# A change to a kernel

A Trainium2 kernel in Tile for eight cores. Each change is traced through the code before it is run; then its result is given, and at the end why.

## The inputs

From the reference program:

~~~python
kernel_name = 'mk_adj_preln_d2_adj_r2_fa68f9'
~~~

The reference program's inputs, by name, type and shape, before any split over the cores:

~~~text
x: bfloat16 [16, 512, 256]
adj: bfloat16 [512, 512]
L0_gnn_w_qkv: bfloat16 [256, 768]
L0_gnn_w_proj: bfloat16 [256, 256]
L0_gnn_b_proj: bfloat16 [256]
L0_gnn_ln_gamma: bfloat16 [256]
L0_gnn_ln_beta: bfloat16 [256]
L1_gnn_Wq: bfloat16 [256, 256]
L1_gnn_bq: bfloat16 [256]
L1_gnn_Wk: bfloat16 [256, 256]
L1_gnn_bk: bfloat16 [256]
L1_gnn_Wv: bfloat16 [256, 256]
L1_gnn_bv: bfloat16 [256]
L1_gnn_Wo: bfloat16 [256, 256]
L1_gnn_bo: bfloat16 [256]
~~~

## The kernel

This version passes the check below.

~~~python
import concourse.bass as bass
import concourse.tile as tile
from concourse import mybir
F32 = mybir.dt.float32
BF16 = mybir.dt.bfloat16
ALU = mybir.AluOpType
AF = mybir.ActivationFunctionType
SCALE = 32.0 ** -0.5
EPS = 1e-5
NEG = -1.0e9
def input_shard_spec():
    return {"x": (("core_a", "core_b", "hbm"), None, None)}
def mask_on_pe(l, b, hf, g, kp):
    return kp == 1 and g == 0
def kernel(tc, ins, outs):
    nc = tc.nc
    out = outs[0]
    with (
        tc.sbuf_pool(name="const", bufs=1) as cp,
        tc.sbuf_pool(name="work", bufs=2) as wp,
        tc.psum_pool(name="ps_s", bufs=2) as ps_s,
        tc.psum_pool(name="ps_o", bufs=2) as ps_o,
        tc.psum_pool(name="ps_m", bufs=2) as ps_m,
    ):
        xs = [cp.tile([128, 4, 256], BF16, name=f"x{b}") for b in range(2)]
        xv = [ins["x"][b].rearrange("(p t) d -> p t d", t=4) for b in range(2)]
        wqkv = cp.tile([128, 2, 768], BF16, name="wqkv")
        adj = cp.tile([128, 4, 512], BF16, name="adj")
        nc.sync.dma_start(out=xs[0][:, 0:2, :], in_=xv[0][:, 0:2, :])
        nc.scalar.dma_start(out=xs[0][:, 2:4, :], in_=xv[0][:, 2:4, :])
        nc.sync.dma_start(out=wqkv[:], in_=ins["L0_gnn_w_qkv"][:].rearrange("(c p) n -> p c n", p=128))
        nc.scalar.dma_start(out=adj[:], in_=ins["adj"][:].rearrange("(p t) d -> p t d", t=4))
        nc.sync.dma_start(out=xs[1][:], in_=xv[1])
        W = {}
        for n in ("L0_gnn_w_proj", "L1_gnn_Wq", "L1_gnn_Wk", "L1_gnn_Wv", "L1_gnn_Wo"):
            W[n] = cp.tile([128, 2, 256], BF16, name="w" + n)
        bc = {}
        for n in ("L0_gnn_b_proj", "L0_gnn_ln_gamma", "L0_gnn_ln_beta", "L1_gnn_bv", "L1_gnn_bo"):
            bc[n] = cp.tile([128, 256], BF16, name="b" + n)
        bcol, braw = {}, {}
        for n in ("L1_gnn_bq", "L1_gnn_bk"):
            braw[n] = cp.tile([128, 2], BF16, name="r" + n)
            bcol[n] = cp.tile([128, 2], F32, name="c" + n)
        def ldw(n):
            nc.sync.dma_start(out=W[n][:], in_=ins[n][:].rearrange("(c p) n -> p c n", p=128))
        def ldb(n):
            nc.sync.dma_start(out=bc[n][:], in_=ins[n][:].unsqueeze(0).broadcast_to([128, 256]))
        ldb("L0_gnn_ln_beta")
        ldw("L0_gnn_w_proj")
        ldb("L0_gnn_b_proj")
        ldb("L0_gnn_ln_gamma")
        for n in ("L1_gnn_Wq", "L1_gnn_Wk", "L1_gnn_Wv"):
            ldw(n)
        for n in ("L1_gnn_bq", "L1_gnn_bk"):
            nc.sync.dma_start(out=braw[n][:], in_=ins[n][:].rearrange("(c p) -> p c", p=128))
        ldb("L1_gnn_bv")
        ldw("L1_gnn_Wo")
        ldb("L1_gnn_bo")
        ident = cp.tile([128, 128], BF16, name="ident")
        nc.gpsimd.memset(ident[:], 0.0)
        nc.gpsimd.affine_select(out=ident[:], in_=ident[:], compare_op=ALU.not_equal, fill=1.0,
                                base=0, pattern=[[-1, 128]], channel_multiplier=1)
        mhalf = cp.tile([128, 4], F32, name="mhalf")
        nc.gpsimd.memset(mhalf[:], -0.5)
        vaug = {}
        for l in range(2):
            for b in range(2):
                vaug[l, b] = cp.tile([128, 4, 8, 33], BF16, name=f"vaug{l}{b}")
                nc.gpsimd.memset(vaug[l, b][:, :, :, 32:33], 1.0)
        for n in ("L1_gnn_bq", "L1_gnn_bk"):
            nc.gpsimd.tensor_copy(bcol[n][:], braw[n][:])
        maskT = cp.tile([128, 4, 512], BF16, name="maskT")
        maskB = cp.tile([128, 4, 512], BF16, name="maskB")
        def masks():
            for kt in range(4):
                mp = ps_m.tile([128, 4, 128], BF16, name="mp", tag="m")
                for t in range(4):
                    nc.tensor.transpose(mp[:, t, :], adj[:, t, :].rearrange("p (a k) -> p a k", k=4)[:, :, kt], ident[:])
                nc.vector.tensor_copy(maskT[:, kt, :], mp[:].rearrange("p t a -> p (t a)"))
                nc.gpsimd.tensor_scalar(maskB[:, kt, :], maskT[:, kt, :], -NEG, NEG, ALU.mult, ALU.add)
        def rstd_of(mv, tag, on_pool=True):
            n = 2
            ve = wp.tile([128, n], F32, name="ve" + tag, tag="ve")
            rstd = wp.tile([128, n], F32, name="rstd" + tag, tag="rstd", bufs=3)
            nc.gpsimd.tensor_scalar(ve[:], mv[:, :, 1], 1.0, EPS, ALU.mult, ALU.add)
            nc.gpsimd.tensor_tensor(rstd[:], ve[:], mhalf[:, 0:n], ALU.pow)
            nmr = wp.tile([128, n], F32, name="nmr" + tag, tag="nmr", bufs=3)
            nc.vector.scalar_tensor_tensor(nmr[:], mv[:, :, 0], -1.0, rstd[:], ALU.mult, ALU.mult)
            return rstd, nmr
        def stats(src, tag):
            mv = wp.tile([128, 2, 2], F32, name="mv" + tag, tag="mv", bufs=3)
            for t in range(2):
                st = wp.tile([128, 6], F32, name="st", tag="st", bufs=4)
                nc.vector.bn_stats(st[:], src[:, t, :])
                nc.vector.bn_aggr(mv[:, t, :], st[:])
            return mv
        class Pro:
            pass
        def pro_half(l, b, X, hf, pr):
            if hf == 0:
                pr.hT = wp.tile([128, 2, 512], BF16, name=f"hT{l}{b}", tag="hT")
            tag = f"{l}{b}{hf}"
            mv = stats(X, tag)
            rstd, nmr = rstd_of(mv, tag)
            h = wp.tile([128, 2, 256], BF16, name="h" + tag, tag="h", bufs=3)
            eng = nc.vector if (l == 0 and b == 0) else nc.gpsimd
            for t in range(2):
                eng.tensor_scalar(h[:, t, :], X[:, t, :], rstd[:, t:t + 1], nmr[:, t:t + 1], ALU.mult, ALU.add)
            hp = ps_m.tile([128, 2, 256], BF16, name="hp", tag="m")
            for t in range(2):
                for c in range(2):
                    nc.tensor.transpose(hp[:, c, t * 128:(t + 1) * 128], h[:, t, c * 128:(c + 1) * 128], ident[:])
            nc.vector.tensor_scalar(pr.hT[:, :, hf * 256:(hf + 1) * 256], hp[:], 0.0, None, ALU.max)
        def pro_v(l, b, hf, pr):
            va = vaug[l, b]
            vp = ps_m.tile([128, 2, 256], F32, name="vp", tag="m")
            for j in range(2):
                t = hf * 2 + j
                for c in range(2):
                    w = wqkv[:, c, 512:768] if l == 0 else W["L1_gnn_Wv"][:, c, :]
                    nc.tensor.matmul(vp[:, j, :], pr.hT[:, c, t * 128:(t + 1) * 128], w, start=(c == 0), stop=(c == 1))
            dst = va[:, 2 * hf:2 * hf + 2, :, 0:32]
            src = vp[:].rearrange("p t (h d) -> p t h d", d=32)
            if l == 0:
                nc.vector.tensor_copy(dst, src)
            else:
                bv = bc["L1_gnn_bv"][:].rearrange("p (h d) -> p h d", d=32).unsqueeze(1).broadcast_to([128, 2, 8, 32])
                nc.vector.tensor_tensor(dst, src, bv, ALU.add)
        def pro_qk(l, b, pr):
            pr.qT = wp.tile([128, 2, 512], BF16, name=f"qT{l}{b}", tag="qT")
            pr.kT = wp.tile([128, 2, 512], BF16, name=f"kT{l}{b}", tag="kT")
            for g in range(2):
                for dst, nm, off in ((pr.qT, "q", 0), (pr.kT, "k", 256)):
                    pp = ps_m.tile([128, 512], F32, name="pp", tag="m")
                    for c in range(2):
                        if l == 0:
                            w = wqkv[:, c, off + g * 128: off + (g + 1) * 128]
                        else:
                            w = W["L1_gnn_W" + nm][:, c, g * 128:(g + 1) * 128]
                        nc.tensor.matmul(pp[:], w, pr.hT[:, c, :], start=(c == 0), stop=(c == 1))
                    if l == 0:
                        if nm == "q":
                            nc.scalar.copy(dst[:, g, :], pp[:])
                        else:
                            nc.vector.tensor_copy(dst[:, g, :], pp[:])
                    else:
                        bia = bcol["L1_gnn_b" + nm][:, g:g + 1]
                        if nm == "q":
                            nc.scalar.activation(dst[:, g, :], pp[:], AF.Identity, bias=bia)
                        else:
                            nc.vector.tensor_scalar(dst[:, g, :], pp[:], bia, None, ALU.add)
        def attn_half(l, b, hf, pr):
            va = vaug[l, b]
            oT = wp.tile([128, 2, 256], BF16, name=f"oT{l}{b}{hf}", tag="oT")
            q0 = hf * 256
            for g in range(2):
                O = ps_o.tile([128, 2, 256], F32, name="O", tag="O")
                for kp in range(2):
                    pe_mask = mask_on_pe(l, b, hf, g, kp)
                    P = wp.tile([128, 4, 2, 256], BF16, name="P", tag="P", bufs=6)
                    mk = maskT[:, 2 * kp:2 * kp + 2, q0:q0 + 256]
                    for hp in range(2):
                        S = ps_s.tile([128, 2, 2, 256], F32, name="S", tag="S")
                        if pe_mask:
                            for j in range(2):
                                nc.tensor.matmul(S[:, j, :, :], ident[:], maskB[:, 2 * kp:2 * kp + 2, q0:q0 + 256],
                                                 start=True, stop=False, skip_group_check=True)
                        for k2 in range(2):
                            kt = kp * 2 + k2
                            for j in range(2):
                                h = hp * 2 + j
                                nc.tensor.matmul(S[:, j, k2, :], pr.kT[32 * h:32 * h + 32, g, kt * 128:(kt + 1) * 128],
                                                 pr.qT[32 * h:32 * h + 32, g, q0:q0 + 256],
                                                 start=(not pe_mask and k2 == 0), stop=True, skip_group_check=True)
                        nc.scalar.activation(P[:, 2 * hp:2 * hp + 2, :, :], S[:], AF.Exp, scale=SCALE)
                    if not pe_mask:
                        nc.vector.tensor_tensor(P[:, 0:3], P[:, 0:3], mk.unsqueeze(1).broadcast_to([128, 3, 2, 256]), ALU.mult)
                        nc.gpsimd.tensor_tensor(P[:, 3], P[:, 3], mk, ALU.mult)
                    for k2 in range(2):
                        kt = kp * 2 + k2
                        for h in range(4):
                            for j in range(2):
                                nc.tensor.matmul(O[:, j, h * 33:(h + 1) * 33], P[:, h, k2, j * 128:(j + 1) * 128],
                                                 va[:, kt, 4 * g + h, :],
                                                 start=(kp == 0 and k2 == 0 and j == 0 and h == 0),
                                                 stop=(kp == 1 and k2 == 1), skip_group_check=True)
                rz = wp.tile([128, 2, 4], F32, name="rz", tag="rz")
                Ov = O[:, :, 0:132].rearrange("p q (h d) -> p q h d", d=33)
                nc.vector.reciprocal(rz[:], Ov[:, :, :, 32])
                osb = wp.tile([128, 2, 128], BF16, name="osb", tag="osb")
                nc.vector.tensor_tensor(osb[:].rearrange("p q (h d) -> p q h d", d=32), Ov[:, :, :, 0:32],
                                        rz[:].unsqueeze(3).broadcast_to([128, 2, 4, 32]), ALU.mult)
                op = ps_m.tile([128, 256], BF16, name="op", tag="m")
                for j in range(2):
                    nc.tensor.transpose(op[:, j * 128:(j + 1) * 128], osb[:, j, :], ident[:])
                nc.vector.tensor_copy(oT[:, g, :], op[:])
            return oT
        def project(oT, w):
            pr = ps_m.tile([128, 2, 256], F32, name="pr", tag="m")
            for j in range(2):
                for c in range(2):
                    nc.tensor.matmul(pr[:, j, :], oT[:, c, j * 128:(j + 1) * 128], w[:, c, :], start=(c == 0), stop=(c == 1))
            return pr
        def b2(t):
            return t[:].unsqueeze(1).broadcast_to([128, 2, 256])
        xb, x1, x1b = {}, {}, {}
        def epi0(b, hf, oT):
            t0 = 2 * hf
            pr = project(oT, W["L0_gnn_w_proj"])
            o = wp.tile([128, 2, 256], F32, name=f"o{b}{hf}", tag="o")
            nc.vector.tensor_tensor(o[:], pr[:], b2(bc["L0_gnn_b_proj"]), ALU.add)
            mv = stats(o, f"e{b}{hf}")
            rstd, nmr = rstd_of(mv, f"e{b}{hf}")
            z = wp.tile([128, 2, 256], BF16, name=f"z{b}{hf}", tag="z")
            xo = wp.tile([128, 2, 256], F32, name=f"xo{b}{hf}", tag="xo")
            X1 = cp.tile([128, 2, 256], F32, name=f"x1_{b}{hf}")
            nc.gpsimd.tensor_tensor(xo[:], o[:], xb[b][:, t0:t0 + 2, :], ALU.add)
            for t in range(2):
                nc.gpsimd.tensor_scalar(z[:, t, :], o[:, t, :], rstd[:, t:t + 1], nmr[:, t:t + 1], ALU.mult, ALU.add)
            nc.vector.tensor_tensor(z[:], z[:], b2(bc["L0_gnn_ln_gamma"]), ALU.mult)
            nc.vector.tensor_tensor(X1[:], z[:], xo[:], ALU.add)
            return X1
        every = {(b, hf): cp.tile([128, 8, 512], BF16, name=f"every{b}{hf}") for b in range(2) for hf in range(2)}
        outv = out[:].rearrange("(r b) (p t) d -> b p r (t d)", b=2, t=4)
        def epi1(b, hf, oT):
            pr = project(oT, W["L1_gnn_Wo"])
            fin = wp.tile([128, 2, 256], BF16, name=f"fin{b}{hf}", tag="fin")
            nc.vector.tensor_tensor(fin[:], pr[:], x1b[b, hf][:], ALU.add)
            ev = every[b, hf]
            with tc.collective(replica_groups=[list(range(8))], shared_outs=[ev[:]], sems=1) as cc:
                (recv,) = cc.sems
                inc = cc.remote_dma_broadcast_einops(ev[:], fin[:].rearrange("p t d -> p (t d)"), remote_sem=recv, repeat="R p f -> S p R f")
                cc.wait_inc(recv, inc, acquire=[ev[:]])
            nc.sync.dma_start(out=outv[b][:, :, hf * 512:(hf + 1) * 512], in_=ev[:])
        def make_xb(b):
            xb[b] = cp.tile([128, 4, 256], F32, name=f"xb{b}")
            nc.gpsimd.tensor_tensor(xb[b][:], xs[b][:], bc["L0_gnn_ln_beta"][:].unsqueeze(1).broadcast_to([128, 4, 256]), ALU.add)
        def make_x1b(b, hf):
            x1b[b, hf] = cp.tile([128, 2, 256], F32, name=f"x1b{b}{hf}")
            nc.gpsimd.tensor_tensor(x1b[b, hf][:], x1[b, hf][:], b2(bc["L1_gnn_bo"]), ALU.add)
        pros = {(l, b): Pro() for l in range(2) for b in range(2)}
        def pro0(b):
            for hf in range(2):
                pro_half(0, b, xs[b][:, 2 * hf:2 * hf + 2, :], hf, pros[0, b])
            pro_qk(0, b, pros[0, b])
            for hf in range(2):
                pro_v(0, b, hf, pros[0, b])
        def layer0(b):
            for hf in range(2):
                oT = attn_half(0, b, hf, pros[0, b])
                x1[b, hf] = epi0(b, hf, oT)
                pro_half(1, b, x1[b, hf], hf, pros[1, b])
                pro_v(1, b, hf, pros[1, b])
            pro_qk(1, b, pros[1, b])
        pro0(0)
        masks()
        make_xb(0)
        make_xb(1)
        pro0(1)
        layer0(0)
        layer0(1)
        for b in range(2):
            for hf in range(2):
                make_x1b(b, hf)
        for b in range(2):
            for hf in range(2):
                oT = attn_half(1, b, hf, pros[1, b])
                epi1(b, hf, oT)
~~~

## The check

Each version is built for the chip and then run in the instruction-level simulator with its race detector on. The run must end, and the outputs must be finite and agree with the reference within bounds. A version can fail by a data race, a semaphore race, a deadlock, NaN or inf, wrong values, a read of memory that it has not written, or a refusal by the build. The simulator fills memory that was never written with NaN and refuses most reads of bytes that still belong to an earlier tile. Tile gives a tile its slot at its first write; tiles of one tag take their slots in the order in which the code first writes them, while other ready work may be reordered; a deadlock over slots is found when the kernel is built.

## Change 1, to the kernel above

~~~diff
--- before.py
+++ after.py
@@ -3,15 +3,30 @@
 from concourse import mybir
 F32 = mybir.dt.float32
 BF16 = mybir.dt.bfloat16
+NEG = -1.0e9
 ALU = mybir.AluOpType
 AF = mybir.ActivationFunctionType
 SCALE = 32.0 ** -0.5
 EPS = 1e-5
-NEG = -1.0e9
+LAG = 3
 def input_shard_spec():
     return {"x": (("core_a", "core_b", "hbm"), None, None)}
-def mask_on_pe(l, b, hf, g, kp):
-    return kp == 1 and g == 0
+def unit_list():
+    us = []
+    for l in range(2):
+        for b in range(2):
+            for hf in range(2):
+                if (l, b, hf) == (0, 0, 0):
+                    us += [(l, b, hf, g, kp, hp) for kp in range(2) for g in range(2) for hp in range(2)]
+                else:
+                    us += [(l, b, hf, g, kp, hp) for g in range(2) for kp in range(2) for hp in range(2)]
+    return us
+def mask_engine(l, b, hf, i):
+    if l == 0:
+        return "VGVEGVVG"[i]
+    if (b, hf) == (1, 1):
+        return "VGVVGVVV"[i]
+    return "VGVVGVVG"[i]
 def kernel(tc, ins, outs):
     nc = tc.nc
     out = outs[0]
@@ -21,6 +36,7 @@
         tc.psum_pool(name="ps_s", bufs=2) as ps_s,
         tc.psum_pool(name="ps_o", bufs=2) as ps_o,
         tc.psum_pool(name="ps_m", bufs=2) as ps_m,
+        tc.manual_schedule(engines={mybir.EngineType.PE}),
     ):
         xs = [cp.tile([128, 4, 256], BF16, name=f"x{b}") for b in range(2)]
         xv = [ins["x"][b].rearrange("(p t) d -> p t d", t=4) for b in range(2)]
@@ -35,10 +51,10 @@
         for n in ("L0_gnn_w_proj", "L1_gnn_Wq", "L1_gnn_Wk", "L1_gnn_Wv", "L1_gnn_Wo"):
             W[n] = cp.tile([128, 2, 256], BF16, name="w" + n)
         bc = {}
-        for n in ("L0_gnn_b_proj", "L0_gnn_ln_gamma", "L0_gnn_ln_beta", "L1_gnn_bv", "L1_gnn_bo"):
+        for n in ("L0_gnn_b_proj", "L0_gnn_ln_gamma", "L0_gnn_ln_beta", "L1_gnn_bo"):
             bc[n] = cp.tile([128, 256], BF16, name="b" + n)
         bcol, braw = {}, {}
-        for n in ("L1_gnn_bq", "L1_gnn_bk"):
+        for n in ("L1_gnn_bq", "L1_gnn_bk", "L1_gnn_bv"):
             braw[n] = cp.tile([128, 2], BF16, name="r" + n)
             bcol[n] = cp.tile([128, 2], F32, name="c" + n)
         def ldw(n):
@@ -49,220 +65,298 @@
         ldw("L0_gnn_w_proj")
         ldb("L0_gnn_b_proj")
         ldb("L0_gnn_ln_gamma")
-        for n in ("L1_gnn_Wq", "L1_gnn_Wk", "L1_gnn_Wv"):
+        for n in ("L1_gnn_Wv", "L1_gnn_Wk", "L1_gnn_Wq"):
             ldw(n)
-        for n in ("L1_gnn_bq", "L1_gnn_bk"):
+        for n in ("L1_gnn_bq", "L1_gnn_bk", "L1_gnn_bv"):
             nc.sync.dma_start(out=braw[n][:], in_=ins[n][:].rearrange("(c p) -> p c", p=128))
-        ldb("L1_gnn_bv")
         ldw("L1_gnn_Wo")
         ldb("L1_gnn_bo")
         ident = cp.tile([128, 128], BF16, name="ident")
         nc.gpsimd.memset(ident[:], 0.0)
         nc.gpsimd.affine_select(out=ident[:], in_=ident[:], compare_op=ALU.not_equal, fill=1.0,
                                 base=0, pattern=[[-1, 128]], channel_multiplier=1)
-        mhalf = cp.tile([128, 4], F32, name="mhalf")
-        nc.gpsimd.memset(mhalf[:], -0.5)
+        epsc = cp.tile([128, 1], F32, name="epsc")
+        nc.gpsimd.memset(epsc[:], EPS)
+        inv = cp.tile([128, 128], BF16, name="inv")
+        nc.gpsimd.memset(inv[:], 1.0 / 128.0)
         vaug = {}
         for l in range(2):
             for b in range(2):
                 vaug[l, b] = cp.tile([128, 4, 8, 33], BF16, name=f"vaug{l}{b}")
                 nc.gpsimd.memset(vaug[l, b][:, :, :, 32:33], 1.0)
-        for n in ("L1_gnn_bq", "L1_gnn_bk"):
-            nc.gpsimd.tensor_copy(bcol[n][:], braw[n][:])
         maskT = cp.tile([128, 4, 512], BF16, name="maskT")
         maskB = cp.tile([128, 4, 512], BF16, name="maskB")
-        def masks():
+        def masks(hf):
             for kt in range(4):
-                mp = ps_m.tile([128, 4, 128], BF16, name="mp", tag="m")
-                for t in range(4):
-                    nc.tensor.transpose(mp[:, t, :], adj[:, t, :].rearrange("p (a k) -> p a k", k=4)[:, :, kt], ident[:])
-                nc.vector.tensor_copy(maskT[:, kt, :], mp[:].rearrange("p t a -> p (t a)"))
-                nc.gpsimd.tensor_scalar(maskB[:, kt, :], maskT[:, kt, :], -NEG, NEG, ALU.mult, ALU.add)
-        def rstd_of(mv, tag, on_pool=True):
-            n = 2
-            ve = wp.tile([128, n], F32, name="ve" + tag, tag="ve")
-            rstd = wp.tile([128, n], F32, name="rstd" + tag, tag="rstd", bufs=3)
-            nc.gpsimd.tensor_scalar(ve[:], mv[:, :, 1], 1.0, EPS, ALU.mult, ALU.add)
-            nc.gpsimd.tensor_tensor(rstd[:], ve[:], mhalf[:, 0:n], ALU.pow)
-            nmr = wp.tile([128, n], F32, name="nmr" + tag, tag="nmr", bufs=3)
-            nc.vector.scalar_tensor_tensor(nmr[:], mv[:, :, 0], -1.0, rstd[:], ALU.mult, ALU.mult)
-            return rstd, nmr
-        def stats(src, tag):
-            mv = wp.tile([128, 2, 2], F32, name="mv" + tag, tag="mv", bufs=3)
+                mp = ps_m.tile([128, 2, 128], BF16, name="mp", tag="m")
+                for j in range(2):
+                    t = 2 * hf + j
+                    nc.tensor.transpose(mp[:, j, :], adj[:, t, :].rearrange("p (a k) -> p a k", k=4)[:, :, kt], ident[:])
+                nc.vector.tensor_scalar(maskT[:, kt, hf * 256:(hf + 1) * 256],
+                                        mp[:].rearrange("p t a -> p (t a)"), 0.0, None, ALU.not_equal)
+                nc.gpsimd.tensor_scalar(maskB[:, kt, hf * 256:(hf + 1) * 256], maskT[:, kt, hf * 256:(hf + 1) * 256],
+                                        -NEG, NEG, ALU.mult, ALU.add)
+                if kt % 2 == 1:
+                    yield 0
+        def ln_stats(src, tag):
+            mv = wp.tile([128, 2, 2], F32, name="mv" + tag, tag="mv", bufs=4)
             for t in range(2):
                 st = wp.tile([128, 6], F32, name="st", tag="st", bufs=4)
                 nc.vector.bn_stats(st[:], src[:, t, :])
                 nc.vector.bn_aggr(mv[:, t, :], st[:])
-            return mv
+            rstd = wp.tile([128, 2], F32, name="rstd" + tag, tag="rstd", bufs=4)
+            nc.scalar.activation(rstd[:], mv[:, :, 1], AF.Ln, bias=epsc[:])
+            nc.scalar.activation(rstd[:], rstd[:], AF.Exp, scale=-0.5)
+            return mv, rstd
         class Pro:
             pass
-        def pro_half(l, b, X, hf, pr):
-            if hf == 0:
-                pr.hT = wp.tile([128, 2, 512], BF16, name=f"hT{l}{b}", tag="hT")
-            tag = f"{l}{b}{hf}"
-            mv = stats(X, tag)
-            rstd, nmr = rstd_of(mv, tag)
-            h = wp.tile([128, 2, 256], BF16, name="h" + tag, tag="h", bufs=3)
+        pros = {(l, b): Pro() for l in range(2) for b in range(2)}
+        for l in range(2):
+            for b in range(2):
+                pr = pros[l, b]
+                pr.hT = cp.tile([128, 2, 512], BF16, name=f"hT{l}{b}")
+                pr.qk = cp.tile([128, 2, 2, 512], BF16, name=f"qk{l}{b}")
+        def pro_h(l, b, hf, X):
+            pr = pros[l, b]
+            mv, rstd = ln_stats(X, f"{l}{b}{hf}")
+            h = wp.tile([128, 2, 256], BF16, name=f"h{l}{b}{hf}", tag="h", bufs=3)
             eng = nc.vector if (l == 0 and b == 0) else nc.gpsimd
             for t in range(2):
-                eng.tensor_scalar(h[:, t, :], X[:, t, :], rstd[:, t:t + 1], nmr[:, t:t + 1], ALU.mult, ALU.add)
+                eng.tensor_scalar(h[:, t, :], X[:, t, :], mv[:, t, 0:1], rstd[:, t:t + 1], ALU.subtract, ALU.mult)
+            pr.h = h
+        def pro_hT(l, b, hf):
+            pr = pros[l, b]
             hp = ps_m.tile([128, 2, 256], BF16, name="hp", tag="m")
             for t in range(2):
                 for c in range(2):
-                    nc.tensor.transpose(hp[:, c, t * 128:(t + 1) * 128], h[:, t, c * 128:(c + 1) * 128], ident[:])
+                    nc.tensor.transpose(hp[:, c, t * 128:(t + 1) * 128], pr.h[:, t, c * 128:(c + 1) * 128], ident[:])
             nc.vector.tensor_scalar(pr.hT[:, :, hf * 256:(hf + 1) * 256], hp[:], 0.0, None, ALU.max)
-        def pro_v(l, b, hf, pr):
-            va = vaug[l, b]
+        def pro_qk(l, b, hf, g):
+            pr = pros[l, b]
+            pp = ps_m.tile([128, 2, 256], F32, name="pp", tag="m")
+            for i, nm in enumerate("qk"):
+                for c in range(2):
+                    if l == 0:
+                        w = wqkv[:, c, i * 256 + g * 128: i * 256 + (g + 1) * 128]
+                    else:
+                        w = W["L1_gnn_W" + nm][:, c, g * 128:(g + 1) * 128]
+                    nc.tensor.matmul(pp[:, i, :], w, pr.hT[:, c, hf * 256:(hf + 1) * 256], start=(c == 0), stop=(c == 1))
+            dst = pr.qk[:, :, g, hf * 256:(hf + 1) * 256]
+            if l == 0 and b == 0:
+                nc.scalar.copy(dst[:, 0], pp[:, 0, :])
+                nc.vector.tensor_copy(dst[:, 1], pp[:, 1, :])
+            elif l == 0:
+                nc.vector.tensor_copy(dst, pp[:])
+            else:
+                for i, nm in enumerate("qk"):
+                    nc.vector.tensor_scalar(dst[:, i], pp[:, i, :], bcol["L1_gnn_b" + nm][:, g:g + 1], None, ALU.add)
+        def pro_v(l, b, hf):
+            pr = pros[l, b]
             vp = ps_m.tile([128, 2, 256], F32, name="vp", tag="m")
             for j in range(2):
                 t = hf * 2 + j
                 for c in range(2):
                     w = wqkv[:, c, 512:768] if l == 0 else W["L1_gnn_Wv"][:, c, :]
                     nc.tensor.matmul(vp[:, j, :], pr.hT[:, c, t * 128:(t + 1) * 128], w, start=(c == 0), stop=(c == 1))
-            dst = va[:, 2 * hf:2 * hf + 2, :, 0:32]
+            dst = vaug[l, b][:, 2 * hf:2 * hf + 2, :, 0:32]
             src = vp[:].rearrange("p t (h d) -> p t h d", d=32)
             if l == 0:
                 nc.vector.tensor_copy(dst, src)
             else:
-                bv = bc["L1_gnn_bv"][:].rearrange("p (h d) -> p h d", d=32).unsqueeze(1).broadcast_to([128, 2, 8, 32])
-                nc.vector.tensor_tensor(dst, src, bv, ALU.add)
-        def pro_qk(l, b, pr):
-            pr.qT = wp.tile([128, 2, 512], BF16, name=f"qT{l}{b}", tag="qT")
-            pr.kT = wp.tile([128, 2, 512], BF16, name=f"kT{l}{b}", tag="kT")
+                nc.scalar.copy(dst, src)
+        def pro_rest(l, b, hf):
+            pro_hT(l, b, hf)
+            yield 1
             for g in range(2):
-                for dst, nm, off in ((pr.qT, "q", 0), (pr.kT, "k", 256)):
-                    pp = ps_m.tile([128, 512], F32, name="pp", tag="m")
-                    for c in range(2):
-                        if l == 0:
-                            w = wqkv[:, c, off + g * 128: off + (g + 1) * 128]
-                        else:
-                            w = W["L1_gnn_W" + nm][:, c, g * 128:(g + 1) * 128]
-                        nc.tensor.matmul(pp[:], w, pr.hT[:, c, :], start=(c == 0), stop=(c == 1))
-                    if l == 0:
-                        if nm == "q":
-                            nc.scalar.copy(dst[:, g, :], pp[:])
-                        else:
-                            nc.vector.tensor_copy(dst[:, g, :], pp[:])
-                    else:
-                        bia = bcol["L1_gnn_b" + nm][:, g:g + 1]
-                        if nm == "q":
-                            nc.scalar.activation(dst[:, g, :], pp[:], AF.Identity, bias=bia)
-                        else:
-                            nc.vector.tensor_scalar(dst[:, g, :], pp[:], bia, None, ALU.add)
-        def attn_half(l, b, hf, pr):
-            va = vaug[l, b]
-            oT = wp.tile([128, 2, 256], BF16, name=f"oT{l}{b}{hf}", tag="oT")
+                pro_qk(l, b, hf, g)
+                yield 0
+            pro_v(l, b, hf)
+            yield 0
+        def project(oT, w, brow):
+            pr = ps_m.tile([128, 2, 256], F32, name="pr", tag="m")
+            for j in range(2):
+                nc.tensor.matmul(pr[:, j, :], inv[:], brow, start=True, stop=False)
+                for c in range(2):
+                    nc.tensor.matmul(pr[:, j, :], oT[:, c, j * 128:(j + 1) * 128], w[:, c, :], start=False, stop=(c == 1))
+            return pr
+        def b2(t):
+            return t[:].unsqueeze(1).broadcast_to([128, 2, 256])
+        xb, x1 = {}, {}
+        crow = cp.tile([128, 256], BF16, name="crow")
+        bvb = cp.tile([128, 2, 128], BF16, name="bvb")
+        def make_crow():
+            for n in ("L1_gnn_bq", "L1_gnn_bk", "L1_gnn_bv"):
+                nc.gpsimd.tensor_copy(bcol[n][:], braw[n][:])
+            for c in range(2):
+                nc.gpsimd.tensor_scalar(bvb[:, c, :], inv[:], 128.0, bcol["L1_gnn_bv"][:, c:c + 1], ALU.mult, ALU.mult)
+            yield 2
+            pc = ps_m.tile([128, 256], F32, name="pc", tag="m")
+            for c in range(2):
+                nc.tensor.matmul(pc[:], bvb[:, c, :], W["L1_gnn_Wo"][:, c, :], start=(c == 0), stop=(c == 1))
+            nc.vector.tensor_tensor(crow[:], pc[:], bc["L1_gnn_bo"][:], ALU.add)
+            yield 0
+        def make_xb(b):
+            xb[b] = cp.tile([128, 4, 256], F32, name=f"xb{b}")
+            nc.gpsimd.tensor_tensor(xb[b][:], xs[b][:], bc["L0_gnn_ln_beta"][:].unsqueeze(1).broadcast_to([128, 4, 256]), ALU.add)
+        every = {(b, hf): cp.tile([128, 8, 512], BF16, name=f"every{b}{hf}") for b in range(2) for hf in range(2)}
+        outv = out[:].rearrange("(r b) (p t) d -> b p r (t d)", b=2, t=4)
+        def emit_scores(u, e):
+            l, b, hf, g, kp, hp = u
+            qk = pros[l, b].qk
             q0 = hf * 256
-            for g in range(2):
-                O = ps_o.tile([128, 2, 256], F32, name="O", tag="O")
-                for kp in range(2):
-                    pe_mask = mask_on_pe(l, b, hf, g, kp)
-                    P = wp.tile([128, 4, 2, 256], BF16, name="P", tag="P", bufs=6)
-                    mk = maskT[:, 2 * kp:2 * kp + 2, q0:q0 + 256]
-                    for hp in range(2):
-                        S = ps_s.tile([128, 2, 2, 256], F32, name="S", tag="S")
-                        if pe_mask:
-                            for j in range(2):
-                                nc.tensor.matmul(S[:, j, :, :], ident[:], maskB[:, 2 * kp:2 * kp + 2, q0:q0 + 256],
-                                                 start=True, stop=False, skip_group_check=True)
-                        for k2 in range(2):
-                            kt = kp * 2 + k2
-                            for j in range(2):
-                                h = hp * 2 + j
-                                nc.tensor.matmul(S[:, j, k2, :], pr.kT[32 * h:32 * h + 32, g, kt * 128:(kt + 1) * 128],
-                                                 pr.qT[32 * h:32 * h + 32, g, q0:q0 + 256],
-                                                 start=(not pe_mask and k2 == 0), stop=True, skip_group_check=True)
-                        nc.scalar.activation(P[:, 2 * hp:2 * hp + 2, :, :], S[:], AF.Exp, scale=SCALE)
-                    if not pe_mask:
-                        nc.vector.tensor_tensor(P[:, 0:3], P[:, 0:3], mk.unsqueeze(1).broadcast_to([128, 3, 2, 256]), ALU.mult)
-                        nc.gpsimd.tensor_tensor(P[:, 3], P[:, 3], mk, ALU.mult)
-                    for k2 in range(2):
-                        kt = kp * 2 + k2
-                        for h in range(4):
-                            for j in range(2):
-                                nc.tensor.matmul(O[:, j, h * 33:(h + 1) * 33], P[:, h, k2, j * 128:(j + 1) * 128],
-                                                 va[:, kt, 4 * g + h, :],
-                                                 start=(kp == 0 and k2 == 0 and j == 0 and h == 0),
-                                                 stop=(kp == 1 and k2 == 1), skip_group_check=True)
+            S = ps_s.tile([128, 2, 2, 256], F32, name="S", tag="S")
+            if e == "E":
+                for j in range(2):
+                    nc.tensor.matmul(S[:, j, :, :], ident[:], maskB[:, 2 * kp:2 * kp + 2, q0:q0 + 256],
+                                     start=True, stop=False, skip_group_check=True)
+            for k2 in range(2):
+                kt = kp * 2 + k2
+                for j in range(2):
+                    h = hp * 2 + j
+                    nc.tensor.matmul(S[:, j, k2, :], qk[32 * h:32 * h + 32, 1, g, kt * 128:(kt + 1) * 128],
+                                     qk[32 * h:32 * h + 32, 0, g, q0:q0 + 256],
+                                     start=(e != "E" and k2 == 0), stop=True, skip_group_check=True)
+            P = wp.tile([128, 2, 2, 256], BF16, name="P", tag="P", bufs=8)
+            nc.scalar.activation(P[:], S[:], AF.Exp, scale=SCALE)
+            return P
+        def emit_mask(u, P, e):
+            l, b, hf, g, kp, hp = u
+            mk = maskT[:, 2 * kp:2 * kp + 2, hf * 256:(hf + 1) * 256]
+            eng = nc.vector if e == "V" else nc.gpsimd
+            eng.tensor_tensor(P[:], P[:], mk.unsqueeze(1).broadcast_to([128, 2, 2, 256]), ALU.mult)
+        Ot, left, oTs = {}, {}, {}
+        def emit_pv(u, P):
+            l, b, hf, g, kp, hp = u
+            key = (l, b, hf, g)
+            first = key not in Ot
+            if first:
+                Ot[key] = ps_o.tile([128, 2, 256], F32, name="O", tag="O")
+                left[key] = 4
+            O = Ot[key]
+            left[key] -= 1
+            for k2 in range(2):
+                kt = kp * 2 + k2
+                for jh in range(2):
+                    h = hp * 2 + jh
+                    for j in range(2):
+                        nc.tensor.matmul(O[:, j, h * 33:(h + 1) * 33], P[:, jh, k2, j * 128:(j + 1) * 128],
+                                         vaug[l, b][:, kt, 4 * g + h, :],
+                                         start=(first and k2 == 0 and jh == 0 and j == 0),
+                                         stop=(left[key] == 0 and k2 == 1), skip_group_check=True)
+            if left[key] == 0:
                 rz = wp.tile([128, 2, 4], F32, name="rz", tag="rz")
                 Ov = O[:, :, 0:132].rearrange("p q (h d) -> p q h d", d=33)
                 nc.vector.reciprocal(rz[:], Ov[:, :, :, 32])
-                osb = wp.tile([128, 2, 128], BF16, name="osb", tag="osb")
+                osb = wp.tile([128, 2, 128], BF16, name="osb", tag="osb", bufs=3)
                 nc.vector.tensor_tensor(osb[:].rearrange("p q (h d) -> p q h d", d=32), Ov[:, :, :, 0:32],
                                         rz[:].unsqueeze(3).broadcast_to([128, 2, 4, 32]), ALU.mult)
-                op = ps_m.tile([128, 256], BF16, name="op", tag="m")
-                for j in range(2):
-                    nc.tensor.transpose(op[:, j * 128:(j + 1) * 128], osb[:, j, :], ident[:])
-                nc.vector.tensor_copy(oT[:, g, :], op[:])
-            return oT
-        def project(oT, w):
-            pr = ps_m.tile([128, 2, 256], F32, name="pr", tag="m")
+                return finish_g(key, osb)
+            return None
+        def finish_g(key, osb):
+            l, b, hf, g = key
+            yield 1
+            op = ps_m.tile([128, 256], BF16, name="op", tag="m")
             for j in range(2):
-                for c in range(2):
-                    nc.tensor.matmul(pr[:, j, :], oT[:, c, j * 128:(j + 1) * 128], w[:, c, :], start=(c == 0), stop=(c == 1))
-            return pr
-        def b2(t):
-            return t[:].unsqueeze(1).broadcast_to([128, 2, 256])
-        xb, x1, x1b = {}, {}, {}
+                nc.tensor.transpose(op[:, j * 128:(j + 1) * 128], osb[:, j, :], ident[:])
+            if (l, b, hf) not in oTs:
+                oTs[l, b, hf] = wp.tile([128, 2, 256], BF16, name=f"oT{l}{b}{hf}", tag="oT")
+                fin = False
+            else:
+                fin = True
+            oT = oTs[l, b, hf]
+            nc.vector.tensor_copy(oT[:, g, :], op[:])
+            yield 1
+            if fin:
+                if l == 0:
+                    yield from epi0(b, hf, oT)
+                else:
+                    yield from epi1(b, hf, oT)
         def epi0(b, hf, oT):
             t0 = 2 * hf
-            pr = project(oT, W["L0_gnn_w_proj"])
-            o = wp.tile([128, 2, 256], F32, name=f"o{b}{hf}", tag="o")
-            nc.vector.tensor_tensor(o[:], pr[:], b2(bc["L0_gnn_b_proj"]), ALU.add)
-            mv = stats(o, f"e{b}{hf}")
-            rstd, nmr = rstd_of(mv, f"e{b}{hf}")
+            pr = project(oT, W["L0_gnn_w_proj"], bc["L0_gnn_b_proj"][:])
+            mv, rstd = ln_stats(pr, f"e{b}{hf}")
+            xo = wp.tile([128, 2, 256], F32, name=f"xo{b}{hf}", tag="xo")
+            nc.vector.tensor_tensor(xo[:], pr[:], xb[b][:, t0:t0 + 2, :], ALU.add)
+            nmr = wp.tile([128, 2], F32, name="nmr", tag="nmr")
+            nc.vector.scalar_tensor_tensor(nmr[:], mv[:, :, 0], -1.0, rstd[:], ALU.mult, ALU.mult)
             z = wp.tile([128, 2, 256], BF16, name=f"z{b}{hf}", tag="z")
-            xo = wp.tile([128, 2, 256], F32, name=f"xo{b}{hf}", tag="xo")
+            for t in range(2):
+                nc.scalar.activation(z[:, t, :], pr[:, t, :], AF.Identity, bias=nmr[:, t:t + 1], scale=rstd[:, t:t + 1])
+            nc.vector.tensor_tensor(z[:], z[:], b2(bc["L0_gnn_ln_gamma"]), ALU.mult)
             X1 = cp.tile([128, 2, 256], F32, name=f"x1_{b}{hf}")
-            nc.gpsimd.tensor_tensor(xo[:], o[:], xb[b][:, t0:t0 + 2, :], ALU.add)
-            for t in range(2):
-                nc.gpsimd.tensor_scalar(z[:, t, :], o[:, t, :], rstd[:, t:t + 1], nmr[:, t:t + 1], ALU.mult, ALU.add)
-            nc.vector.tensor_tensor(z[:], z[:], b2(bc["L0_gnn_ln_gamma"]), ALU.mult)
-            nc.vector.tensor_tensor(X1[:], z[:], xo[:], ALU.add)
-            return X1
-        every = {(b, hf): cp.tile([128, 8, 512], BF16, name=f"every{b}{hf}") for b in range(2) for hf in range(2)}
-        outv = out[:].rearrange("(r b) (p t) d -> b p r (t d)", b=2, t=4)
+            nc.gpsimd.tensor_tensor(X1[:], z[:], xo[:], ALU.add)
+            x1[b, hf] = X1
+            pro_h(1, b, hf, X1)
+            yield 7
+            yield from pro_rest(1, b, hf)
         def epi1(b, hf, oT):
-            pr = project(oT, W["L1_gnn_Wo"])
+            pr = project(oT, W["L1_gnn_Wo"], crow[:])
             fin = wp.tile([128, 2, 256], BF16, name=f"fin{b}{hf}", tag="fin")
-            nc.vector.tensor_tensor(fin[:], pr[:], x1b[b, hf][:], ALU.add)
+            nc.vector.tensor_tensor(fin[:], pr[:], x1[b, hf][:], ALU.add)
             ev = every[b, hf]
             with tc.collective(replica_groups=[list(range(8))], shared_outs=[ev[:]], sems=1) as cc:
                 (recv,) = cc.sems
                 inc = cc.remote_dma_broadcast_einops(ev[:], fin[:].rearrange("p t d -> p (t d)"), remote_sem=recv, repeat="R p f -> S p R f")
                 cc.wait_inc(recv, inc, acquire=[ev[:]])
             nc.sync.dma_start(out=outv[b][:, :, hf * 512:(hf + 1) * 512], in_=ev[:])
-        def make_xb(b):
-            xb[b] = cp.tile([128, 4, 256], F32, name=f"xb{b}")
-            nc.gpsimd.tensor_tensor(xb[b][:], xs[b][:], bc["L0_gnn_ln_beta"][:].unsqueeze(1).broadcast_to([128, 4, 256]), ALU.add)
-        def make_x1b(b, hf):
-            x1b[b, hf] = cp.tile([128, 2, 256], F32, name=f"x1b{b}{hf}")
-            nc.gpsimd.tensor_tensor(x1b[b, hf][:], x1[b, hf][:], b2(bc["L1_gnn_bo"]), ALU.add)
-        pros = {(l, b): Pro() for l in range(2) for b in range(2)}
-        def pro0(b):
+            yield 0
+        active = []
+        def add(gen, at):
+            active.append([at, gen])
+        def run_fillers(slot, n):
+            while n > 0:
+                for e in active:
+                    if e[0] <= slot:
+                        break
+                else:
+                    return
+                try:
+                    d = next(e[1])
+                    e[0] = slot + d
+                except StopIteration:
+                    active.remove(e)
+                    continue
+                n -= 1
+        def pro0b1():
             for hf in range(2):
-                pro_half(0, b, xs[b][:, 2 * hf:2 * hf + 2, :], hf, pros[0, b])
-            pro_qk(0, b, pros[0, b])
-            for hf in range(2):
-                pro_v(0, b, hf, pros[0, b])
-        def layer0(b):
-            for hf in range(2):
-                oT = attn_half(0, b, hf, pros[0, b])
-                x1[b, hf] = epi0(b, hf, oT)
-                pro_half(1, b, x1[b, hf], hf, pros[1, b])
-                pro_v(1, b, hf, pros[1, b])
-            pro_qk(1, b, pros[1, b])
-        pro0(0)
-        masks()
-        make_xb(0)
-        make_xb(1)
-        pro0(1)
-        layer0(0)
-        layer0(1)
+                pro_h(0, 1, hf, xs[1][:, 2 * hf:2 * hf + 2, :])
+                yield 3
+                yield from pro_rest(0, 1, hf)
+        def seq(*gens):
+            for g in gens:
+                yield from g
+        def one(f, *a):
+            f(*a)
+            yield 0
+        for hf in range(2):
+            pro_h(0, 0, hf, xs[0][:, 2 * hf:2 * hf + 2, :])
+            pro_hT(0, 0, hf)
+            if hf == 0:
+                pro_qk(0, 0, 0, 0)
+                pro_qk(0, 0, 0, 1)
         for b in range(2):
-            for hf in range(2):
-                make_x1b(b, hf)
-        for b in range(2):
-            for hf in range(2):
-                oT = attn_half(1, b, hf, pros[1, b])
-                epi1(b, hf, oT)
+            make_xb(b)
+        add(seq(masks(0), one(pro_v, 0, 0, 0), one(pro_qk, 0, 0, 1, 0), one(pro_qk, 0, 0, 1, 1),
+                one(pro_v, 0, 0, 1), masks(1), make_crow()), 0)
+        add(pro0b1(), 6)
+        units = unit_list()
+        Ps = {}
+        for s in range(len(units) + LAG):
+            if s < len(units):
+                u = units[s]
+                e = mask_engine(u[0], u[1], u[2], s % 8)
+                Ps[s] = emit_scores(u, e)
+                if e != "E":
+                    emit_mask(u, Ps[s], e)
+            if s == 0:
+                run_fillers(s, 3)
+            if s >= LAG:
+                gen = emit_pv(units[s - LAG], Ps.pop(s - LAG))
+                if gen is not None:
+                    d = next(gen)
+                    active.insert(0, [s + d, gen])
+            run_fillers(s, 1 if s >= 4 else 2)
+        s = len(units) + LAG
+        while active:
+            s += 1
+            run_fillers(s, 8)
~~~

### Trace

1. The hunks, in order.
   - Constants: `LAG = 3`, `unit_list()`, and `mask_engine()` returning letters from 8-character strings.
   - `tc.manual_schedule(engines={mybir.EngineType.PE})`: the PE order becomes the code's order.
   - `bv` moves from a broadcast row to columns `braw`/`bcol`; `Wv`, `Wk`, `Wq` load in a new order.
   - `mhalf` is removed; `epsc` and `inv` are new constants.
   - `masks(hf)` becomes a generator writing `maskT` and `maskB` for 256 columns.
   - `ln_stats` uses Ln and Exp on ScalarE with `epsc`.
   - `hT` and `qk` move to the const pool; `pro_h`, `pro_hT`, `pro_qk`, `pro_v` work per half.
   - `project` adds a bias matmul from `inv`; `make_crow` builds `crow`.
   - `emit_scores`, `emit_mask`, `emit_pv` and `finish_g` use S, P (bufs=8), O, `osb` and `op`.
   - `epi0` and `epi1` are generators; `make_x1b` goes.
   - The driver loops over units with `run_fillers`.

2. Bias through PE. `inv` holds 1/128 in every element and `brow` is the bias row broadcast over 128 partitions, so the contraction sums 128 copies of bias/128 = bias. 1/128 is exact in BF16. The group opens with `start=True`, then adds with `start=False`. The two j groups share a 2 KiB bank (2 x 256 x 4 B), but j=0 finishes before j=1 opens, and the second clear removes bits, not data, as the Trainium skill's PSUM page states. This closes.

3. `crow`: `bvb[:, c, :]` is 1/128 * 128 * bv, a [K, 128] operand. Its product with Wo puts bv @ Wo in every row, and bo is added. Softmax weights sum to one, so moving bv past the attention is correct algebra. `bcol` is written in the same generator before `bvb` reads it. Closed.

4. Operands: the GpSimd additions read SBUF only. In `epi0`, `xo` and the statistics read `pr` on VectorE, and `z` reads it on ScalarE; Tile serializes same-bank engines. `nc.vector.tensor_tensor(xo[:], pr[:], xb...)` has a single PSUM input. No illegal operand appears here.

5. PV accumulation: O is [128, 2, 256] F32, one bank. `first and k2 == 0 and jh == 0 and j == 0` puts one clear in the bank; later columns find clear bits and overwrite. For half (0,0,0) the two g groups are open together, in two O tiles with bufs=2, thus separate banks. Group g0 ends at pv of unit 5, g1 at unit 7. Next, (0,0,1) g0 starts at pv of unit 8, after the readers of the first O were emitted. Closed.

6. Who writes `maskT` before its first read? Before the loop the code calls `pro_h`, `pro_hT`, `pro_qk(0,0,0,0)`, `pro_qk(0,0,0,1)` and `make_xb`. `add(seq(masks(0), ...), 0)` only stores a generator; its body runs at the first `next`.
   - Trip s=0: u = (0,0,0,0,0,0), e = "VGVEGVVG"[0] = "V".
   - `Ps[s] = emit_scores(u, e)` reads `qk` columns 0:256 of g=0, already written.
   - Then `if e != "E": emit_mask(u, Ps[s], e)` issues a VectorE product reading `maskT[:, 0:2, 0:256]`.
   - Only afterwards comes `if s == 0: run_fillers(s, 3)`, whose first `next` writes `maskT[:, 0, 0:256]` and `maskT[:, 1, 0:256]`.
   Could Tile move the read behind the write? Tile derives dependencies from the traced order, so this read precedes the write, and the later write becomes a write-after-read that waits on it. `manual_schedule` names PE and supplies no mask data. No earlier line writes `maskT` under any name. The read is of a tile that has never been written, on every schedule.

7. Remaining places: the first trips of the fillers. At s=0, three steps run `masks(0)` twice and `pro_v(0,0,0)`, and two more run `pro_qk(0,0,1,0)` and `pro_qk(0,0,1,1)`. At s=1: `pro_v(0,0,1)` and half of `masks(1)`. At s=2: the other half and the first part of `make_crow`. Unit 3 ("E") reads `maskB` for kt 0 and 1, written at s=0. The first PV at s=3 reads `vaug[0,0]` kt 0 and 1, written at s=0. Those are in time.

8. A middle trip: does `pro0b1` finish `qk01` in time? It starts at s=6 (`pro_h`, yield 3, so due at 9). PV of unit 5 at s=8 inserts a finisher in front, due at 9. With one step per slot: s=9 finisher A; s=10 A ends and `pro_hT` hf=0 runs; s=11 and 12 finisher B and `epi0`; s=13 and 14 `pro_qk` g=0 and g=1 of hf=0; s=15 finisher C; s=16 `pro_v`; s=17 `pro_h` hf=1, due again at 20. Unit 18 is (0,1,0,g=0,kp=1,hp=0), reading k columns 256:512 of `qk01`, which `pro_qk` of hf=1 writes only after slot 20. A second read before its write therefore follows, at s=18.

9. Last trips: the loop ends at s = 66, then `while active` drains the finishers with 8 steps per slot; a step with a due time ahead waits for s to rise. The drain terminates, so no hang arises there.

10. Weighing: steps 6 and 8 both give reads ahead of their only writers, and neither depends on timing. The `maskT` read comes first, in the very first unit. NaN-filled bytes would spread into P and the output, but the unwritten read itself is met before any output is checked. The forecast is a failure by reading memory never written, with `maskT` at s=0 as its place.

Verdict before the run: it reads memory that it has not written, or goes out of bounds (chance of passing: 3 in 100).

### Result

The version read memory that it had not written, or went out of bounds.

~~~text
concourse.bass_interp.WorkerFailure: Worker process crashed during simulation: 1 (exit code 1), 2 (exit code 1), 3 (exit code 1), 4 (exit code 1), 5 (exit code 1), 6 (exit code 1), 7 (exit code 1)
Worker 1 raised RuntimeError: Attempt to read data for sbuf tensor maskT_164 (id: 32) accessed memory that's uninitialized
(The other workers' errors are in this exception's `raised`, and on stderr.)
~~~

## Trying a fix

Step 6 found it: `maskT_164`, reported uninitialized on worker 1, is `maskT`, read at s=0 before `run_fillers(s, 3)` first runs `masks(0)`. That call must precede the unit. Step 8's late `qk01` columns need two filler steps per slot, because `1 if s >= 4` starves them.

~~~diff
--- before.py
+++ after.py
@@ -343,4 +343,6 @@
         Ps = {}
         for s in range(len(units) + LAG):
+            if s == 0:
+                run_fillers(s, 3)
             if s < len(units):
                 u = units[s]
@@ -349,6 +351,4 @@
                 if e != "E":
                     emit_mask(u, Ps[s], e)
-            if s == 0:
-                run_fillers(s, 3)
             if s >= LAG:
                 gen = emit_pv(units[s - LAG], Ps.pop(s - LAG))
@@ -356,5 +356,5 @@
                     d = next(gen)
                     active.insert(0, [s + d, gen])
-            run_fillers(s, 1 if s >= 4 else 2)
+            run_fillers(s, 2)
         s = len(units) + LAG
         while active:
~~~

The masks now precede unit 0. With two steps, `qk01` for hf=1 is written at s=16, before unit 18, and `pro_v` follows at s=17. `pro_hT(1, 0, 0)` runs at s=19, before `epi0` at s=20 replaces `pr.h`; the pair for b=1 runs at 35 and 36. Layer 1 is complete by s=45, before unit 48. Tile counts are unchanged. The remaining risk is a slot deadlock or a bound that the crash hid. Chance of passing: 87 in 100.

The patched version passed the check.

The run confirms that the three edits together pass the check; it was not run on a chip, and no hunk was tested alone. By count the patch cures the late writes. Two filler steps per slot are enough for the `qk01` columns, but the try's "need" is too strict: the start of `pro0b1` at slot 6 and its `yield 3` delay those columns too. The patch gives up the one-step pacing from s=4, and unit 0's score matmuls now follow `masks(0)` and `pro_v` in PE's fixed order. `pr.h` is still one attribute for both halves, safe only while `pro_hT` precedes the next `pro_h`; keying it by `hf` would mend that.

## Why change 1 failed

The deciding rule comes from the code and the message: a tile's writer must be traced before its reader, since dependencies follow the traced order. In the earlier passing kernel, `masks()` was called before `layer0(0)`, and `pro0(1)` before `layer0(1)`.

The same rule covers step 8's columns, by recount only, as no run reported them. `pr.h` has a rule of its own: a name must not be rebound before its last use. With one step per slot, `epi0(0, 1)` at s=20 rebinds it before `pro_hT(1, 0, 0)` at s=21.

A chip would be harmed too (not run): the code multiplies the exponentials by leftover bytes instead of the mask.

The trace in hindsight. Step 6 decided it, and the message confirms the tensor. Recounting the fillers by hand gives step 7's order and step 8's slots, with `pro_h` of the second half at s=17, due at 20.

The first run stopped earlier, so step 8's second fault was never seen by itself. The patched version removes it by count: `run_fillers(s, 2)` brings `pro_h` of that half to s=12 and its two `pro_qk` calls to s=16. The trace did not follow `pr.h` across halves, where one step per slot also goes wrong. Nor did it follow `vaug[0, 1]`: PV of unit 18 at s=21 reads kt 2 and 3, which `pro_v(0, 1, 1)` has not yet written; the patch brings that call to s=17. No step rested on left-out lines.

To carry over. When straight-line setup becomes generators drained inside a unit loop, run the first trip and each change of batch by hand, checking that every tile's writer is traced before its first reader and that no shared name is rebound before its last use.
